# A change to a kernel

A Trainium2 kernel in raw Bass. Each change is traced through the code before it is run; then its result is given, and at the end why.

## The inputs

From the reference program:

~~~python
kernel_name = 'mk_lm_tower_d2_tok_ids512_r4_09aa1a'
~~~

The reference program's inputs, by name, type and shape:

~~~text
x: int32 [4, 512]
L0_tok_glove_tab: float32 [25000, 75]
L0_tok_fast_tab: float32 [25000, 75]
L0_tok_levy_tab: float32 [25000, 75]
L0_tok_W_glove: float32 [128, 75]
L0_tok_b_glove: float32 [128]
L0_tok_W_fast: float32 [128, 75]
L0_tok_b_fast: float32 [128]
L0_tok_W_levy: float32 [128, 75]
L0_tok_b_levy: float32 [128]
L0_tok_gW1_glove: float32 [10, 75]
L0_tok_gb1_glove: float32 [10]
L0_tok_gW2_glove: float32 [1, 10]
L0_tok_gb2_glove: float32 [1]
L0_tok_gW1_fast: float32 [10, 75]
L0_tok_gb1_fast: float32 [10]
L0_tok_gW2_fast: float32 [1, 10]
L0_tok_gb2_fast: float32 [1]
L0_tok_gW1_levy: float32 [10, 75]
L0_tok_gb1_levy: float32 [10]
L0_tok_gW2_levy: float32 [1, 10]
L0_tok_gb2_levy: float32 [1]
L0_attn_qkv_w: float32 [128, 384]
L0_attn_qkv_b: float32 [384]
L0_attn_ln_g: float32 [128]
L0_attn_ln_b: float32 [128]
L0_attn_out_w: float32 [128, 128]
L0_attn_out_b: float32 [128]
L0_ffn_gfc1_w: float32 [128, 128]
L0_ffn_gfc1_b: float32 [128]
L0_ffn_gfc2_w: float32 [8, 128]
L0_ffn_gfc2_b: float32 [8]
L0_ffn_W1: float32 [512, 128]
L0_ffn_b1: float32 [512]
L0_ffn_W2: float32 [128, 512]
L0_ffn_b2: float32 [128]
L0_ffn_ln_g: float32 [128]
L0_ffn_ln_b: float32 [128]
L0_ffn_tv_W1: float32 [8, 512, 128]
L0_ffn_tv_b1: float32 [8, 512]
L0_ffn_tv_W2: float32 [8, 128, 512]
L0_ffn_tv_b2: float32 [8, 128]
L0_ffn_tv_ln_g: float32 [8, 128]
L0_ffn_tv_ln_b: float32 [8, 128]
L1_attn_gamma: float32 [128]
L1_attn_w_qkv: float32 [128, 1536]
L1_attn_b_qkv: float32 [1536]
L1_attn_w_a: float32 [128, 512]
L1_attn_b_a: float32 [512]
L1_attn_w_out: float32 [512, 128]
L1_attn_b_out: float32 [128]
L1_ffn_gate_w: float32 [128, 8]
L1_ffn_w1: float32 [8, 128, 512]
L1_ffn_b1: float32 [8, 512]
L1_ffn_w2: float32 [8, 512, 128]
L1_ffn_b2: float32 [8, 128]
L1_ffn_ln_g: float32 [128]
L1_ffn_ln_b: float32 [128]
~~~

## The kernel

This version passes the check below. Parts that the changes do not touch are left out, as marked.

~~~python
from contextlib import ExitStack
import concourse.bass as bass
from concourse import mybir
ALU = mybir.AluOpType
ACT = mybir.ActivationFunctionType
F32 = mybir.dt.float32
I32 = mybir.dt.int32
X = mybir.AxisListType.X
HALF_PI = 1.5707963267948966
LN_EXP, TANH_SIN, GELU = "natural_log_exp_and_others", "silu_and_others", "gelu_and_others"
P = 128
B, S, D = 4, 512, 128
T = S // P
# ... lines 14 to 17 left out
E, FF = 8, 512
FC = FF // P
J = P // E
HEADS1, HD1 = 8, 64
# ... lines 22 to 27 stand in the diff
FILL = (9, 9, 9, 8, 8)
FILL_W = 3 * XW
PHASES = ((2, 17), (B - 1, 22))
NT = tuple(n for b, n in PHASES)
# ... lines 32 to 43 left out
LN_INV_MAX = 18.420680743952367
STEPS = {
# ... lines 46 to 57 left out
    "C.pe": ["trc", "trs", "kv", "o0", "o1"],
    "C.act": ["qc", "qs"],
    "C.dve": ["kv0", "kv1", "km0", "km1", "den0", "den1", "z", "o0", "o1"],
# ... lines 61 to 82 left out
    "F.dvee": ["e%d" % p for p in range(PAIRS)],
    "F.dves": [x % p for p in range(PAIRS) for x in ("sum%d", "cut%d")],
    "F.dveq": [x % p for p in range(PAIRS) for x in ("q%d", "k%d")],
    "F.pool": ["hb"],
    "F.pe": ["tr"],
    "F.pea": ["a%d" % p for p in range(PAIRS)],
    "F.pev": ["v%d" % t for t in range(T)],
    "F.peq": [x % p for p in range(PAIRS) for x in ("q%d", "k%d")],
    "F.act": ["xT"],
    "F.acte": ["e%d" % p for p in range(PAIRS)],
# ... lines 93 to 101 stand in the diff
    "S.act2": ["s"],
    "G.dve": ["m0", "m1"],
    "G.dve2": ["h"],
    "I.dve": ["st%d" % t for t in range(T)] + ["mv%d" % t for t in range(T)] + ["ve", "vv"] + ["y%d" % t for t in range(T)]
    + ["s1", "s2"] + ["max", "sub", "den", "rden", "p"] + ["top%d" % t for t in range(T)]
    + ["at%d" % t for t in range(T)] + ["is0", "is1"],
# ... lines 108 to 112 left out
    "R.dve": ["m", "w", "xw"] + ["c%d" % t for t in range(T)] + ["rk", "at", "pk", "pr", "pi"],
# ... lines 114 to 119 left out
    "K.dve2": ["y"],
    "K.dve": ["w1"],
    "K.pe": ["up"],
    "K.pe2": ["down"],
# ... lines 124 to 127 left out
    "J.dve2": ["h0", "h1"],
# ... lines 129 to 186 left out
def lm_tower(nc, a, out):
    xs = nc.dram_tensor("dealt", (ROWS, XW), F32, kind="Internal").ap()
    yo = nc.dram_tensor("experts_out", (2 * B * S, D), F32, kind="Internal").ap()
    ctx = ExitStack()
    with ctx:
        def sb(name, shape, dt=F32):
            return ctx.enter_context(nc.sbuf_tensor(name, shape, dt))
# ... lines 194 to 198 left out
        def wait(eng, step, b):
            if b >= 0:
                eng.wait_ge(sem[step.rsplit(".", 1)[0]], count(step, b))
# ... lines 202 to 204 left out
        def did(ins, step, b):
            name = step.rsplit(".", 1)[0]
            emitted[name] = emitted.get(name, 0) + 1
            assert emitted[name] == count(step, b), (step, b, emitted[name])
            ins.then_inc(sem[name], 1)
        def carve(arena, size):
            used = [0]
            def take(shape):
                n = 1
                for k in shape[1:]:
                    n *= k
                view = arena[0:shape[0], used[0]:used[0] + n]
                used[0] += n
                assert used[0] <= size, used[0]
                if len(shape) == 3:
                    view = view.rearrange("p (a b) -> p a b", a=shape[1])
                elif len(shape) == 4:
                    view = view.rearrange("p (a b c) -> p a b c", a=shape[1], b=shape[2])
                return view
            take.used = used
            return take
# ... lines 226 to 228 left out
        def few(name, shape, dt=F32):
            view = place_few(shape)
            return view if dt == F32 else view.bitcast(dt)
# ... lines 232 to 237 left out
        take = carve(arena1, SIZE1)
        e_in = [take([P, T, TABLES * DIM]) for i in range(B)]
        e_sc = [take([P, T, ES]) for i in range(2)]
        e_pr = take([P, T, TABLES * DIM])
        eT1 = [take([P, S]) for i in range(2)]
        eT2 = [take([ES - P, S]) for i in range(2)]
        ht = sb("ht", [P, FC, S])
        w1m = sb("w1m", [P, FF])
        w2m = sb("w2m", [P, FF])
        wide = sb("wide", [P, D])
        junk = ht[:, 0, :]
# ... lines 249 to 255 stand in the diff
        hid = [ht[:, i, :] for i in range(DEEP)]
        rt = few("rt", [P, 4, T, E])
        goal = [few("goal%d" % i, [P, 2, T], I32) for i in range(B)]
        spot = few("spot", [P, T, E])
# ... lines 260 to 267 left out
        before = few("before", [P, B * T + 1, E])
# ... lines 269 to 277 left out
        la = sb("la", [P, PAIRS, S])
        take = carve(la[:].rearrange("p a b -> p (a b)"), PAIRS * S)
        gw1 = take([GATE_H, TABLES, DIM + 1])
        gw2 = take([GATE_H, TABLES])
        gw2b = take([GATE_H, TABLES, P])
        wtok1 = take([P, D])
        wtok2 = take([ES - P, D])
        lnr = take([E + 1, 2 * D])
        lnco = take([E + 1, P])
        gatev = take([P, TABLES, DIM + 1])
# ... lines 288 to 323 left out
        xT_f = sb("xT_f", [P, S])
        mean = xT_f[:, 0:P]
# ... lines 326 to 350 left out
        vv = sb("vv", [P, T, HEADS1 * HD1])
        lb = sb("lb", [P, PAIRS, S])
        kk, qq = la, lb
        yg = [x.rearrange("p (t k c) -> p t k c", k=2, t=T) for x in (
            qkv[:].rearrange("p t c -> p (t c)")[:, 0:2 * T * D], vv[:].rearrange("p t c -> p (t c)")[:, 0:2 * T * D],
# ... lines 356 to 362 stand in the diff
        rw1 = big[:, 0:E * FF].rearrange("p (e f) -> p e f", e=E)
        rw2 = big[:, E * FF:].rearrange("p (e f) -> p e f", e=E)
        ej, ejn = (x[:].rearrange("p t c -> p (t c)")[:, T * XW:T * XW + max(NT) * 2 * E].rearrange("p (n e) -> p n e", e=2 * E)
                   for x in (sq, fs))
# ... lines 367 to 394 left out
        full = rank[:, 2 * P + E:2 * P + E + 2 * E + 1]
        number = rank[:, 2 * P + E + 2 * E + 1:]
        wq = sb("wq", [P, 4 * 512])
        cols = wq[:, 0:S]
        wo1 = sb("wo1", [P, PAIRS, D])
        bq1 = few("bq1", [P, 3, PAIRS])
        nba = few("nba", [P, PAIRS])
        bv1 = sb("bv1", [P, HEADS1 * HD1])
# ... lines 403 to 409 stand in the diff
        eb1 = few("eb1", [P, E, FC])
        eb2 = sb("eb2", [E, D])
        b2e = sb("b2e", [P, E * D])
        rix = few("rix", [P, T, E], mybir.dt.uint32)
        r1 = few("r1", [P, 4, T])
        one = few("one", [P, 1])
        eps = few("eps", [P, 1])
        bank = [ctx.enter_context(nc.psum_tensor("bank%d" % i, [P, S], F32)) for i in range(8)]
        READ = {"T.tr1": "T.act.eT1", "T.tr2": "T.act.eT2", "T.h": "T.acth.h", "T.xT": "T.act.xT",
                "C.trc": "C.act.qc", "C.trs": "C.act.qs", "C.kv": "C.dve.km1", "C.o0": "C.dve.o0",
# ... lines 420 to 426 stand in the diff
        READ.update({"F.a%d" % p: "F.acte.e%d" % p for p in range(PAIRS)})
        READ.update({"F.v%d" % t: "F.dvev.v%d" % t for t in range(T)})
        READ.update({"F.q%d" % p: "F.dveq.q%d" % p for p in range(PAIRS)})
        READ.update({"F.k%d" % p: "F.dveq.k%d" % p for p in range(PAIRS)})
        READ.update({"A.qkv%d" % t: "A.dve.qkv%d" % t for t in range(T)})
        GROUPS = {("T", 3): ["tr1", "tr2"], ("T", 5): ["xT"], ("T", 7): ["h"],
                  ("A", 2): ["qkv%d" % t for t in range(T)],
                  ("C", 0): ["trc", "trs", "kv"], ("C", 2): ["o0", "o1"], ("O", 2): ["tr"], ("O", 4): ["out"],
# ... lines 435 to 441 stand in the diff
            GROUPS["F", 7 + 8 * p] = ["a%d" % p]
            GROUPS["F", 13 + 8 * p] = ["q%d" % p, "k%d" % p]
        def turns(engine):
# ... lines 445 to 449 left out
        ring = [g for s, b, ph in turns("pe") for g in [(s + "." + x, b) for x in GROUPS.get((s, ph), [])]
                if g[0] != "G.tr" or b % T < T - 1]
        for i, (g, b) in enumerate(ring):
            place[g, b] = (bank[i % RING], ring[i - RING] if i >= RING else None)
        def room(pe, g, b):
            at, last = place[g, b]
            if last:
                wait(pe, READ[last[0]], state(last[1]) if last[0] == "G.tr" else last[1])
            else:
                pe.wait_ge(s_banks, 2)
                pe.wait_ge(s_made, 2)
            return at
        def of(g, b):
            return place[g, b][0]
# ... lines 464 to 489 left out
        s_xg = [ctx.enter_context(nc.semaphore("s_xg%d" % q)) for q in range(len(BATCHES))]
        s_yo = [ctx.enter_context(nc.semaphore("s_yo%d" % q)) for q in range(len(BATCHES))]
        s_ew = [ctx.enter_context(nc.semaphore("s_ew%d" % e)) for e in range(E)]
# ... lines 493 to 498 stand in the diff
            for section, b, ph in turns(engine):
                programs[section](b, ph)
        @block.sync
        def _(sp):
# ... lines 503 to 516 left out
            for dst, src in ((wq, a["wq"]), (wo1, a["wo1"]), (bq1, a["bq1"]), (bv1, row("bv1", HEADS1 * HD1)),
                             (bo1, row("bo1", D)), (gam, a["gam"]), (causal, a["causal"])):
                sp.dma_start(dst[:], src).then_inc(s_w2, 16)
            for dst, src in ((gate, a["gate"]), (lngb1, a["lngb1"]), (eb1, a["eb1"]), (eb2, a["eb2"]), (rank, a["rank"]), (ids, a["ids"]),
                             (b2e, a["eb2"].rearrange("e d -> (e d)").rearrange("(o n) -> o n", o=1).to_broadcast([P, E * D]))):
# ... lines 522 to 524 left out
            part = xs.rearrange("r c -> (r c)").rearrange("(p k j) -> p k j", p=P, j=FILL_W)
            for i, n in enumerate(FILL):
                k = sum(FILL[:i])
                sp.dma_start(part[:, k:k + n, :], ones.unsqueeze(1).to_broadcast([P, n, FILL_W])).then_inc(s_zero, 16)
            sp.dma_start(yo.rearrange("(b p x) d -> b p x d", b=B, p=P)[B - 1], zeros.unsqueeze(1).to_broadcast([P, 2 * T, D]))\
              .then_inc(s_zero, 16)
            def section_X(q, ph):
# ... lines 532 to 539 left out
                if FIRST[f] + j == LATE:
                    wait(sp, "F.pea.a%d" % (PAIRS - 1), B - 1)
                    wait(sp, "F.pev.v%d" % (T - 1), B - 1)
                    wait(sp, "F.peq.k%d" % (PAIRS - 1), B - 1)
                    sp.dma_start(cols, row("cols", S)).then_inc(s_cols, 16)
                for t in range(j, j + m):
                    at = sp.value_load(off[f][0:1, t:t + 1], min_val=0, max_val=E * CAP)
                    sp.dma_start(tiles(f, t, 1)[:, 0, :], xs[bass.ds(at, P), :]).then_inc(s_xg[q], 16)
            def section_M(b, ph):
                if b == 0:
# ... lines 550 to 553 left out
                    wait(sp, "G.pe3.out", B * T - 1)
# ... lines 555 to 560 left out
            def section_U(b, ph):
                if b < B - 1:
                    wait(sp, "Y.dve.h1", b)
                    part = slice(0, T)
                else:
                    wait(sp, "J.dve2.h%d" % ph, 0)
                    part = slice(ph * T // 2, (ph + 1) * T // 2)
                sp.dma_start(out[b * S:(b + 1) * S, :].rearrange("(t p) d -> p t d", p=P)[:, part],
                             h[:, b * T:(b + 1) * T, :][:, part]).then_inc(s_out, 16)
# ... lines 570 to 572 left out
        def _(pool):
            def gather(b):
                for t in range(T):
                    pool.indirect_dma_start(
                        e_in[b][:, t, :], None, a["tables"],
                        bass.IndirectOffsetOnAxis(ap=idx[:, b * T + t:b * T + t + 1], axis=0)).then_inc(s_gather[b], 16)
# ... lines 579 to 653 left out
            def section_I(b, ph):
                i = b % 2
                if ph == 1:
                    wait(pool, "I.dve.vv", b)
# ... lines 658 to 669 left out
            def section_W(n, ph):
                f, j = OF_TILE[n]
                wait(pool, "K.dve2.y", n)
                at = tiles(f, j, 1)[:, 0, :]
# ... lines 674 to 679 left out
        def _(pe):
# ... lines 681 to 729 left out
            def section_C(b, ph):
# ... lines 731 to 747 left out
                if ph == 2:
                    for n in range(2):
# ... lines 750 to 752 left out
                        for j in range(2):
                            t = 2 * n + j
                            at = p[:, j * (D + HEADS0):(j + 1) * (D + HEADS0)]
# ... lines 756 to 758 left out
            def section_O(b, ph):
                i = b % 2
                if ph == 2:
                    p = room(pe, "O.tr", b)
                    wait(pe, "C.dve.o1", b)
# ... lines 764 to 782 left out
            def section_H(b, ph):
# ... lines 784 to 794 left out
                if ph in (4, 6):
# ... lines 796 to 798 left out
                    for r in range(2):
                        for c in range(4):
                            last = pe.matmul(p[2 * J * c:2 * J * (c + 1), :], selg[i][:, r, :], w[:, 2 * c + r, :],
                                             start=(r == 0), stop=(r == 1), skip_group_check=True)
                    did(last, "H.pe." + name, b)
                if ph == 4:
                    p = room(pe, "H.b", b)
# ... lines 806 to 809 left out
            def section_E(b, ph):
                if ph < 2:
                    for c in (2 * ph, 2 * ph + 1):
                        p = room(pe, "E.up%d" % c, b)
                        wait(pe, "H.dve.b1", b)
                        did(pe.matmul(p[:], w1m[:, c * P:(c + 1) * P], xT_d[:], start=True, stop=True), "E.pe.up%d" % c, b)
                if ph == 3:
                    p = room(pe, "E.down", b)
                    wait(pe, "H.dve.w2", b)
                    for c in range(FC):
                        wait(pe, "E.act.ht%d" % c, b)
                        for t in range(T):
                            last = pe.matmul(p[:, t * P:(t + 1) * P], ht[:, c, t * P:(t + 1) * P],
                                             w2m[:, c * D:(c + 1) * D], start=(c == 0 and t == 0), stop=(c == FC - 1),
                                             skip_group_check=True)
                    did(last, "E.pe.down", b)
            def section_F(b, ph):
                i = b % 2
                if ph == 3:
                    p = room(pe, "F.tr", b)
# ... lines 830 to 832 left out
                    did(last, "F.pe.tr", b)
                if ph == 5:
                    if b == 0:
                        pe.wait_ge(s_w2, 16 * 7)
# ... lines 837 to 844 stand in the diff
                        if b == 0:
                            pe.wait_ge(s_w2, 16 * 7)
                        p = room(pe, "F.a%d" % j, b)
                        wait(pe, "F.act.xT", b)
                        did(pe.matmul(p[:], wq[:, 3 * 512 + j * P:3 * 512 + (j + 1) * P], xT_f[:], start=True, stop=True),
                            "F.pea.a%d" % j, b)
                    if (ph - 7) % 8 == 6:
# ... lines 852 to 873 stand in the diff
                    for j in range(PAIRS):
# ... lines 875 to 895 stand in the diff
                    wait(pe, "S.act.kt", state(n))
                    wait(pe, "S.act2.s", state(n) - 1)
                    for j in range(PAIRS):
                        last = pe.matmul(bank[7][:, j * P:(j + 1) * P], kt[state(n) % 2][:, j, :], vv[:, c, j * P:(j + 1) * P],
                                         start=(c == 0 and j == 0), stop=True, skip_group_check=True)
# ... lines 901 to 907 stand in the diff
            def section_I(b, ph):
                if ph == 3:
                    p = room(pe, "I.tr", b)
# ... lines 911 to 914 left out
                if ph == 5:
                    p = room(pe, "I.lg", b)
# ... lines 917 to 920 left out
            def section_R(b, ph):
                if ph == 1:
                    p = room(pe, "R.cnt", b)
# ... lines 924 to 927 left out
            def section_Q(q, ph):
                g, j0, m = BATCHES[q]
                if ph == 0:
                    p = room(pe, "Q.tr", q)
# ... lines 932 to 935 left out
            def section_K(n, ph):
                g, j = OF_TILE[n]
                if ph == 1:
                    p = room(pe, "K.up", n)
# ... lines 940 to 956 left out
            def section_J(i, ph):
# ... lines 958 to 962 left out
                wait(pe, "K.dve2.y", n)
                for t in range(T):
                    last = pe.matmul(bank[7][:, t * P:(t + 1) * P], onto[i % SPOTS][:, t * P:(t + 1) * P],
                                     tiles(g, j, 1)[:, 0, 0:D], start=(i == 0 and t == 0), stop=(n == TILES - 1),
                                     skip_group_check=True)
# ... lines 968 to 975 left out
        def _(act):
# ... lines 977 to 989 left out
            act.activation(wide[:], wo0[:], ACT.Copy, scale=lngb0[:, 0:1]).then_inc(s_raw, 1)
            act.wait_ge(s_fold, 1)
            act.activation(wqkv0[:], bank[5][:, 0:3 * D], ACT.Copy).then_inc(s_made, 1)
            act.wait_ge(s_fold, 2)
            act.activation(wo0[:], bank[4][:, 0:D], ACT.Copy).then_inc(s_made, 1)
# ... lines 995 to 1019 left out
            def section_B(b, ph):
                qk = qkv[:, :, 0:2 * D]
# ... lines 1022 to 1036 left out
                if ph == 4:
# ... lines 1038 to 1041 left out
                    wait(act, "C.pe.o1", b - 1)
# ... lines 1043 to 1093 left out
            def section_F(b, ph):
                if ph == 1:
                    inverse_root("F", b, ve_f[:], 0.0, low[:], rstd_f[:])
                if ph == 4:
                    if b == 0:
                        act.wait_ge(s_w2, 16 * 7)
                        act.activation(gam2[:], gam[:], ACT.Copy, scale=float(D) ** 0.5).then_inc(s_gam, 1)
                        act.activation(nba[:], bq1[:, 2, :], ACT.Copy, scale=-1.0).then_inc(s_gam, 1)
                        act.wait_ge(s_gam, 2)
                    wait(act, "F.pe.tr", b)
                    wait(act, "F.pev.v3", b - 1)
                    wait(act, "F.peq.k3", b - 1)
                    did(act.activation(xT_f[:], of("F.tr", b)[:], ACT.Copy, scale=gam2[:]), "F.act.xT", b)
                if ph >= 7:
                    j, step = (ph - 7) // 8, (ph - 7) % 8
                    if step == 1:
                        tables(LN_EXP)
                        wait(act, "F.pea.a%d" % j, b)
                        if b:
                            wait(act, "S.pe.tr", state((b - 1) * T + 2))
                            wait(act, "G.pe.qk1", (b - 1) * T + 3)
                        did(act.activation(la[:, j, :], of("F.a%d" % j, b)[:], ACT.Exp, scale=-1.0, bias=nba[:, j:j + 1]),
                            "F.acte.e%d" % j, b)
                    if step == 3:
                        tables(LN_EXP)
                        wait(act, "F.dvee.e%d" % j, b)
                        did(act.activation(la[:, j, :], la[:, j, :], ACT.Ln, bias=one[:]), "F.actl.l%d" % j, b)
                    if step == 5:
                        tables(LN_EXP)
                        wait(act, "F.dves.cut%d" % j, b)
                        did(act.activation(lb[:, j, :], lb[:, j, :], ACT.Exp, scale=-1.0), "F.actc.cum%d" % j, b)
                        did(act.activation(la[:, j, :], la[:, j, :], ACT.Exp), "F.actc.inv%d" % j, b)
            def section_G(n, ph):
                k, c = n % 2, n % T
                if ph == 3 and c < T - 1:
                    if n == 0:
                        wait(act, "T.peh.h", B - 1)
                    wait(act, "S.pe.tr", state(n))
                    wait(act, "S.pe2.kv", state(n) - 2)
                    did(act.activation(kt[state(n) % 2][:].rearrange("p a b -> p (a b)"), of("G.tr", n)[:], ACT.Copy),
                        "S.act.kt", state(n))
# ... lines 1135 to 1141 stand in the diff
                    did(act.activation(ss[k][:].rearrange("p a b -> p (a b)"), bank[7][:], ACT.Copy, scale=HD1 ** -0.5),
                        "S.act2.s", state(n))
            def section_I(b, ph):
                if ph == 4:
# ... lines 1146 to 1149 left out
                    did(act.activation(xT_i[:], of("I.tr", b)[:], ACT.Identity, bias=lngb1[:, 1:2], scale=lngb1[:, 0:1]),
# ... lines 1151 to 1161 left out
            def section_Q(q, ph):
                g, j0, m = BATCHES[q]
                if ph == 1:
                    wait(act, "Q.pe.tr", q)
                    did(act.activation(tiles(g, j0, m)[:, :, 0:D],
                                       of("Q.tr", q)[:, 0:m * P].rearrange("p (j d) -> p j d", j=m),
                                       ACT.Identity, bias=lngb1[:, 1:2], scale=lngb1[:, 0:1]), "Q.act.x", q)
            def section_K(n, ph):
                g, j = OF_TILE[n]
                if ph == 2:
# ... lines 1172 to 1175 left out
                    wait(act, "K.pe2.down", n - DEEP)
# ... lines 1177 to 1193 left out
        def _(dve):
            dve.wait_ge(s_wtok, 16 * 6)
            dve.tensor_copy(gw2b[:], gw2[:].unsqueeze(2).to_broadcast([GATE_H, TABLES, P])).then_inc(s_gw2b, 1)
# ... lines 1197 to 1219 left out
            dve.tensor_copy(gb[:], lngb0[:, 1:2].to_broadcast([P, P])).then_inc(s_raw, 1)
# ... lines 1221 to 1267 left out
            def section_B(b, ph):
                qk = qkv[:, :, 0:2 * D].rearrange("p t (g c) -> p t g c", c=HD0)
# ... lines 1270 to 1296 left out
            def section_C(b, ph):
                i = b % 2
                if ph == 1:
                    wait(dve, "C.pe.kv", b)
                    wait(dve, "C.pe.o1", b - 1)
# ... lines 1302 to 1308 left out
                if ph == 3:
                    part = [of("C.o%d" % n, b)[:, 0:2 * (D + HEADS0)].rearrange("p (t c) -> p t c", t=2) for n in range(2)]
# ... lines 1311 to 1323 left out
            def section_O(b, ph):
                i = b % 2
                if ph == 0:
                    wait(dve, "C.dve.o1", b)
# ... lines 1328 to 1367 left out
            def section_E(b, ph):
                hb = h[:, b * T:(b + 1) * T, :]
                if ph == 4:
# ... lines 1371 to 1376 left out
                    for t in range(T):
                        did(dve.scalar_tensor_tensor(res[:, t, :], res[:, t, :], mv_e[:, t, 0:1], lnw[:, 0, :],
                                                     ALU.subtract, ALU.mult), "E.dve.g%d" % t, b)
                if ph == 6:
                    wait(dve, "E.actr.rstd", b)
                    wait(dve, "D.pool.hb", b)
                    for t in range(T):
                        wait(dve, "E.dve.g%d" % t, b)
                        ht_ = h[:, b * T + t, :]
                        did(dve.scalar_tensor_tensor(ht_, res[:, t, :], rstd_e[:, t:t + 1], ht_, ALU.mult, ALU.add),
                            "E.dve.h%d" % t, b)
            def section_F(b, ph):
                i = b % 2
                hb = h[:, b * T:(b + 1) * T, :]
                if ph == 0:
                    wait(dve, "E.dve.h3", b)
                    statistics("F", b, hb, stat_f, mv_f)
                    did(dve.tensor_scalar(low[:], mv_f[:, :, 1], EPS, 1e-24, ALU.add, ALU.mult), "F.dve.lo", b)
                    wait(dve, "F.dve.lo", b)
                    did(dve.scalar_tensor_tensor(ve_f[:], mv_f[:, :, 1], float(D), low[:], ALU.mult, ALU.max),
# ... lines 1397 to 1400 left out
                if ph == 6:
                    if b == 0:
                        dve.wait_ge(s_w2, 16 * 7)
                    wait(dve, "G.pe2.av", (b - 1) * T + 3)
                    for t in range(T):
                        wait(dve, "F.pev.v%d" % t, b)
                        did(dve.tensor_tensor(vv[:, t, :], of("F.v%d" % t, b)[:], bv1[:], ALU.add), "F.dvev.v%d" % t, b)
                if ph >= 7:
                    j, step = (ph - 7) // 8, (ph - 7) % 8
                    if step == 2:
                        wait(dve, "F.acte.e%d" % j, b)
                        did(dve.tensor_scalar(la[:, j, :], la[:, j, :], 1e10, None, ALU.min), "F.dvee.e%d" % j, b)
                    if step == 4:
                        wait(dve, "G.pe2.av", (b - 1) * T + 3)
                        wait(dve, "F.actl.l%d" % j, b)
# ... lines 1416 to 1422 stand in the diff
                        did(dve.scalar_tensor_tensor(qq[:, j, :], of("F.q%d" % j, b)[:], bq1[:, 0, j:j + 1], lb[:, j, :],
                                                     ALU.add, ALU.mult), "F.dveq.q%d" % j, b)
                        wait(dve, "F.actc.inv%d" % j, b)
                        wait(dve, "F.peq.k%d" % j, b)
                        did(dve.scalar_tensor_tensor(kk[:, j, :], of("F.k%d" % j, b)[:], bq1[:, 1, j:j + 1], la[:, j, :],
                                                     ALU.add, ALU.mult), "F.dveq.k%d" % j, b)
            def section_G(n, ph):
                if ph == 1:
                    if n == 0:
                        wait(dve, "T.peh.h", B - 1)
# ... lines 1433 to 1440 stand in the diff
                    did(dve.tensor_tensor(h[:, n, :], h[:, n, :], of("G.out", n)[:, 0:D], ALU.add), "G.dve2.h", n)
            def section_I(b, ph):
                i = b % 2
                hb = h[:, b * T:(b + 1) * T, :]
                if ph == 0:
                    wait(dve, "G.dve2.h", b * T + 3)
                    statistics("I", b, hb, stat_i, mv_i)
                    did(dve.tensor_scalar(ve_i[:, 0], mv_i[:, :, 1], EPS, None, ALU.add), "I.dve.ve", b)
                    did(dve.tensor_scalar(ve_i[:, 1], mv_i[:, :, 1], 1.0 + EPS, EPS * EPS, ALU.mult, ALU.add), "I.dve.vv", b)
# ... lines 1450 to 1454 left out
                if ph == 2:
                    wait(dve, "I.pool.rstd", b)
                    for t in range(T):
                        did(dve.tensor_scalar(xy[i][:, :, t, 0:D], hb[:, t, :].unsqueeze(1).to_broadcast([P, 2, D]), mv_i[:, t, 0:1], rstd_i[:, 1, t:t + 1],
                                              ALU.subtract, ALU.mult), "I.dve.y%d" % t, b)
                if ph == 3:
                    wait(dve, "I.actx.x3", b - 1)
                    did(dve.scalar_tensor_tensor(s1_i[:, 1], mv_i[:, :, 0], -1.0, rstd_i[:, 0], ALU.mult, ALU.mult), "I.dve.s1", b)
                    did(dve.tensor_scalar(s1_i[:, 0], rstd_i[:, 0], 1.0, None, ALU.add), "I.dve.s2", b)
                if ph == 6:
                    wait(dve, "I.pe.lg", b)
                    lgt = of("I.lg", b)[:, 0:T * E].rearrange("p (t e) -> p t e", t=T)
                    did(dve.tensor_reduce(r1[:, 0], lgt, X, ALU.max), "I.dve.max", b)
                    wait(dve, "I.dve.max", b)
                    did(dve.tensor_tensor(rt[:, 0], lgt, r1[:, 0].unsqueeze(2).to_broadcast([P, T, E]), ALU.subtract),
# ... lines 1470 to 1490 left out
            def section_R(b, ph):
# ... lines 1492 to 1500 left out
                if ph == 2:
# ... lines 1502 to 1506 left out
                    at = before[:, b * T:(b + 1) * T + 1, :]
# ... lines 1508 to 1516 left out
                    wait(dve, "R.dve.at", b)
# ... lines 1518 to 1607 left out
            def section_K(n, ph):
                g, j = OF_TILE[n]
                if ph == 0:
# ... lines 1611 to 1618 left out
                    if n < WAYS:
                        wait(dve, "C.pe.o1", B - 1)
                    did(dve.tensor_copy(w1s[n % WAYS][:], big[:, bass.ds(e * FF, FF)]), "K.dve.w1", n)
                if ph == 4:
                    wait(dve, "K.pe2.down", n)
# ... lines 1624 to 1640 left out
            def section_J(i, ph):
                if ph == 0:
                    n = LATE + i
                    g, j = OF_TILE[n]
                    if i == 0:
                        dve.wait_ge(s_cols, 16)
                        wait(dve, "G.pe2.av", B * T - 1)
                    dve.wait_ge(s_xg[BATCH_OF[n]], 16 * BATCHES[BATCH_OF[n]][2])
                    wait(dve, "J.pe.sum", i - SPOTS)
                    at = tiles(g, j, 1)[:, 0, :]
                    did(dve.tensor_scalar(onto[i % SPOTS], cols, at[:, D + 1:D + 2], at[:, D + 2:D + 3],
                                          ALU.is_equal, ALU.mult), "J.dve.place", i)
                if ph == 2:
# ... lines 1654 to 1656 left out
                    for k in range(2):
                        part = slice(k * S // 2, (k + 1) * S // 2)
# ... lines 1659 to 1663 left out
def lay(i):
    import numpy as np
    def col(x):
        return np.asarray(x).reshape(-1, P).T
    a = {}
    a["idx"] = np.asarray(i["x"]).reshape(B * T, P).T
    names = ("glove", "fast", "levy")
    a["tables"] = np.concatenate([np.asarray(i["L0_tok_%s_tab" % n]) for n in names], axis=1)
    a["gw1"] = np.stack([np.concatenate([i["L0_tok_gW1_" + n], np.asarray(i["L0_tok_gb1_" + n])[:, None]], axis=1)
                         for n in names], axis=1)
    a["gw2"] = np.stack([np.asarray(i["L0_tok_gW2_" + n])[0] for n in names], axis=1)
    a["gb2"] = np.concatenate([i["L0_tok_gb2_" + n] for n in names])
    a["wtok"] = np.concatenate([np.asarray(i["L0_tok_W_" + n]).T for n in names]
                               + [np.asarray(i["L0_tok_b_" + n])[None] for n in names])
# ... lines 1678 to 1681 left out
    a["lngb0"] = np.stack([i["L0_attn_ln_g"], i["L0_attn_ln_b"]], axis=1)
    f = {k[7:]: np.asarray(v) for k, v in i.items() if k.startswith("L0_ffn_")}
    a["g1t"] = f["gfc1_w"].T
    a["g2r"] = np.repeat(f["gfc2_w"].T, J, axis=1)
    a["gcol"] = np.stack([f["gfc1_b"], np.repeat(f["gfc2_b"], J)], axis=1)
    a["w1t"] = f["W1"].T
    a["w2t"] = f["W2"].T.reshape(FC, P, D).transpose(1, 0, 2).reshape(P, FC * D)
    a["tv1"] = f["tv_W1"].transpose(0, 2, 1).reshape(E, D // J, J, FF).transpose(0, 2, 1, 3).reshape(P, D // J, FF)
    a["tv2"] = f["tv_W2"].transpose(0, 2, 1).reshape(E, FC, P // J, J, D).transpose(0, 3, 2, 1, 4).reshape(P, P // J, FC * D)
# ... lines 1691 to 1694 left out
    sel = np.zeros((P, 2, 2 * J), np.float32)
    for p in range(P):
        for r in range(2):
            sel[p, r, J * r + p % J] = 1
    a["sel"] = sel
    a["lnr"] = np.concatenate([np.concatenate([f["tv_ln_g"], f["tv_ln_b"]], axis=1),
                               np.concatenate([f["ln_g"], f["ln_b"]])[None]])
# ... lines 1702 to 1713 stand in the diff
    a["eb1"] = m["b1"].reshape(E, FC, P).transpose(2, 0, 1)
    a["eb2"] = m["b2"]
    a["rank"] = np.concatenate([np.triu(np.ones((P, P), np.float32), 1), np.ones((P, P), np.float32)]
                               + [np.tile(np.arange(n, dtype=np.float32) * k, (P, 1))
                                  for n, k in ((E, 1), (2 * E + 1, P), (max(NT), 1))], axis=1).astype(np.float32)
    a["ids"] = np.arange(2 * B * S, dtype=np.int32).reshape(B, P, T, 2).transpose(1, 0, 3, 2)
    a["cols"] = np.arange(2, 2 + S, dtype=np.float32)
    spots = np.broadcast_to(a["cols"].reshape(T, P).T[:, None, None, :], (P, B, 2, T))
    a["ids"] = np.stack([a["ids"], np.ascontiguousarray(spots).view(np.int32)], axis=4)
    a["ew1"] = m["w1"].transpose(1, 0, 2)
    a["ew2"] = m["w2"].reshape(E, FC, P, D).transpose(2, 0, 1, 3).reshape(P, E, FC * D)
    return {k: np.ascontiguousarray(v) for k, v in a.items()}
def kernel(**inputs):
    import numpy as np
# ... lines 1728 to 1736 left out
    return np.asarray(got.results[0]["out"]).reshape(B, S, D)
~~~

## The check

Each version is built for the chip and then run in the instruction-level simulator with its race detector on. The run must end, and the outputs must be finite and agree with the reference within bounds. A version can fail by a data race, a semaphore race, a deadlock, NaN or inf, wrong values, a read of memory that it has not written, or a refusal by the build. The simulator fills memory that was never written with NaN and refuses most reads of bytes that still belong to an earlier tile.

## Change 1, to the kernel above

~~~diff
--- before.py
+++ after.py
@@ -22,6 +22,8 @@
 PAIRS = HEADS1 * HD1 // P
 EPS = 1e-5
 LN_MERGE = 0.03
+HALF = P // 2
+SIMW = P + HALF
 CAP = B * S
 ROWS = E * CAP + P
 XW = D + 3
@@ -93,9 +95,9 @@
     "F.actl": ["l%d" % p for p in range(PAIRS)],
     "F.actc": [x % p for p in range(PAIRS) for x in ("cum%d", "inv%d")],
     "G.pe": ["qk0", "qk1"],
-    "G.pe2": ["av"],
+    "G.pe2": ["low", "old", "av"],
     "G.pe3": ["out"],
-    "G.act": ["o"],
+    "G.act": ["o0", "o1"],
     "S.pe": ["tr"],
     "S.pe2": ["kv"],
     "S.act": ["kt"],
@@ -249,7 +251,8 @@
         gb = sb("gb", [P, P])
         take = carve(arena1, SIZE1)
         kt = [take([P, PAIRS, P]) for i in range(2)]
-        sim = [take([P, 2, PAIRS, P]) for i in range(2)]
+        spare = [take([P, 2 * S]) for i in range(2)]
+        sim = [x[:, 0:2 * 2 * SIMW].rearrange("p (m g c) -> p m g c", m=2, g=2) for x in spare]
         oc = [take([P, PAIRS, P]) for i in range(2)]
         ss = [take([P, PAIRS, P]) for i in range(2)]
         xg0 = take([P, OWN, XW])
@@ -356,7 +359,7 @@
             vv[:].rearrange("p t c -> p (t c)")[:, 2 * T * D:], la[:].rearrange("p a b -> p (a b)")[:, 0:2 * T * D])]
         ones = w1s[0][:, 0:FILL_W]
         zeros = w1s[1][:, 0:D]
-        onto = [x[:].rearrange("p a b c -> p (a b c)")[:, i * S:(i + 1) * S] for x in sim for i in range(2)]
+        onto = [x[:, i * S:(i + 1) * S] for x in spare for i in range(2)]
         big = sb("big", [P, 2 * E * FF])
         tv1 = big[:, 0:E * FF].rearrange("p (i f) -> p i f", i=E)
         tv2 = big[:, E * FF:].rearrange("p (i f) -> p i f", i=E)
@@ -403,7 +406,7 @@
         bo1 = sb("bo1", [P, D])
         gam = few("gam", [P, 1])
         gam2 = few("gam2", [P, 1])
-        causal = sb("causal", [P, P])
+        causal = few("causal", [P, SIMW])
         low = few("low", [P, T])
         gate = few("gate", [P, E])
         lngb1 = few("lngb1", [P, 2])
@@ -420,7 +423,7 @@
                 "C.o1": "C.dve.o1", "O.tr": "O.act.oT", "O.out": "O.dve.h3",
                 "D.tr": "D.act.xT", "H.gh": "H.act.gh", "H.g": "H.dve.g", "H.w1": "H.dve.w1", "H.w2": "H.dve.w2",
                 "H.b": "H.dve.b2", "E.down": "E.dve.res", "F.tr": "F.act.xT", "G.tr": "S.act.kt",
-                "G.qk0": "G.dve.m0", "G.qk1": "G.dve.m1", "G.av": "G.act.o", "G.out": "G.dve2.h",
+                "G.qk0": "G.dve.m0", "G.qk1": "G.dve.m1", "G.av0": "G.act.o0", "G.av1": "G.act.o1", "G.out": "G.dve2.h",
                 "I.tr": "I.act.xT", "I.lg": "I.dve.sub", "R.cnt": "R.dve.rk", "Q.tr": "Q.act.x",
                 "K.up": "K.dve2.y"}
         READ.update({"E.up%d" % c: "E.act.ht%d" % c for c in range(FC)})
@@ -435,7 +438,7 @@
                   ("D", 3): ["tr"], ("H", 0): ["gh"], ("H", 2): ["g"], ("H", 4): ["w1", "b"], ("H", 6): ["w2"],
                   ("E", 0): ["up0", "up1"], ("E", 1): ["up2", "up3"], ("E", 3): ["down"],
                   ("F", 3): ["tr"], ("F", 5): ["v%d" % t for t in range(T)],
-                  ("G", 0): ["qk0", "qk1"], ("G", 2): ["tr"], ("G", 4): ["av"], ("G", 8): ["out"],
+                  ("G", 0): ["qk0", "qk1"], ("G", 2): ["tr"], ("G", 4): ["av0", "av1"], ("G", 8): ["out"],
                   ("I", 3): ["tr"], ("I", 5): ["lg"],
                   ("R", 1): ["cnt"], ("Q", 0): ["tr"], ("K", 1): ["up"]}
         for p in range(PAIRS):
@@ -493,6 +496,10 @@
         s_yg = [ctx.enter_context(nc.semaphore("s_yg%d" % b)) for b in range(B + 1)]
         s_out = ctx.enter_context(nc.semaphore("s_out"))
         block = ctx.enter_context(nc.Block())
+        side = [slice(0, HALF), slice(HALF, P)]
+        def halves(tokens, j):
+            view = tokens.rearrange("p (c h t) -> p c h t", c=T, h=2)
+            return view[:, :, ::-1] if j % 2 else view
         def row(name, n):
             return a[name].rearrange("(o n) -> o n", o=1).to_broadcast([P, n])
         def each(engine, programs):
@@ -837,8 +844,13 @@
                     for t in range(T):
                         p = room(pe, "F.v%d" % t, b)
                         wait(pe, "F.act.xT", b)
-                        did(pe.matmul(p[:], xT_f[:, t * P:(t + 1) * P], wq[:, 2 * 512:3 * 512], start=True, stop=True),
-                            "F.pev.v%d" % t, b)
+                        for k in range(2):
+                            for half in range(2):
+                                last = pe.matmul(p[side[half ^ k], :].rearrange("p (g k c) -> p k g c", g=2, k=2)[:, k],
+                                                 xT_f[:, t * P + half * HALF:t * P + (half + 1) * HALF],
+                                                 wq[:, 2 * 512:3 * 512].rearrange("p (g k c) -> p k g c", g=2, k=2)[:, k],
+                                                 start=True, stop=True)
+                        did(last, "F.pev.v%d" % t, b)
                 if ph >= 7:
                     j = (ph - 7) // 8
                     if (ph - 7) % 8 == 0:
@@ -852,22 +864,28 @@
                         for at, name in enumerate("qk"):
                             p = room(pe, "F.%s%d" % (name, j), b)
                             wait(pe, "F.act.xT", b)
-                            did(pe.matmul(p[:], wq[:, at * 512 + j * P:at * 512 + (j + 1) * P], xT_f[:], start=True, stop=True),
-                                "F.peq.%s%d" % (name, j), b)
+                            did(pe.matmul(halves(p[:], 0), wq[:, at * 512 + j * P:at * 512 + (j + 1) * P],
+                                          halves(xT_f[:], at * j), start=True, stop=True), "F.peq.%s%d" % (name, j), b)
             def section_G(n, ph):
                 b, c = n // T, n % T
                 k = n % 2
                 tk = slice(c * P, (c + 1) * P)
+                low, high = slice(c * P, c * P + HALF), slice(c * P + HALF, (c + 1) * P)
                 if ph == 0:
                     half = [room(pe, "G.qk%d" % m, n) for m in range(2)]
-                    for j in range(PAIRS):
-                        wait(pe, "F.dveq.k%d" % j, b)
-                        for m in range(2):
-                            rows = slice(m * HD1, (m + 1) * HD1)
-                            last = pe.matmul(half[m][:, j * P:(j + 1) * P], kk[rows, j, tk], qq[rows, j, tk],
-                                             start=True, stop=True)
-                            if j == PAIRS - 1:
-                                did(last, "G.pe.qk%d" % m, n)
+                    for g in range(2):
+                        at = g * SIMW
+                        for j in (2 * g, 2 * g + 1):
+                            wait(pe, "F.dveq.k%d" % j, b)
+                            for m in range(2):
+                                pe.matmul(half[m][side[j % 2], at:at + P], kk[side[m], j, (low, high)[j % 2]], qq[side[m], j, tk],
+                                          start=True, stop=True)
+                        for j in (2 * g, 2 * g + 1):
+                            for m in range(2):
+                                last = pe.matmul(half[m][side[1 - j % 2], at + P:at + SIMW], kk[side[m], j, (high, low)[j % 2]],
+                                                 qq[side[m], j, high], start=True, stop=True)
+                                if j == PAIRS - 1:
+                                    did(last, "G.pe.qk%d" % m, n)
                 if ph == 2 and c < T - 1:
                     p = room(pe, "G.tr", n)
                     wait(pe, "F.dveq.k3", b)
@@ -875,21 +893,51 @@
                         last = pe.transpose(p[:, j * P:(j + 1) * P], kk[:, j, tk], ident[:])
                     did(last, "S.pe.tr", state(n))
                 if ph == 4:
-                    p = room(pe, "G.av", n)
+                    part = [room(pe, "G.av%d" % i, n) for i in range(2)]
+                    def new_low(j, m):
+                        g, r = j // 2, j % 2
+                        return pe.matmul(part[r][side[m ^ r], g * P:(g + 1) * P],
+                                         vv[side[r], c, (2 * j + m) * HD1:(2 * j + m + 1) * HD1], sim[k][side[r], m, g, 0:P],
+                                         start=(g == 0), stop=False, skip_group_check=True)
+                    def new_high(j, m):
+                        g, r = j // 2, j % 2
+                        return pe.matmul(part[r][side[m ^ r], g * P + HALF:(g + 1) * P],
+                                         vv[side[1 - r], c, (2 * j + m) * HD1:(2 * j + m + 1) * HD1],
+                                         sim[k][side[1 - r], m, g, P:SIMW], start=False, stop=True, skip_group_check=True)
+                    def old(j, m):
+                        g, r = j // 2, j % 2
+                        return pe.matmul(part[r][side[m ^ r], g * P:(g + 1) * P],
+                                         ss[(n - 1) % 2][side[m], j, side[m]], qq[side[m], j, tk],
+                                         start=False, stop=False, skip_group_check=True)
                     wait(pe, "F.dvev.v3", b)
                     wait(pe, "G.dve.m1", n)
-                    for j in range(PAIRS):
-                        for m in range(2):
-                            last = pe.matmul(p[m * HD1:(m + 1) * HD1, j * P:(j + 1) * P],
-                                             vv[:, c, (2 * j + m) * HD1:(2 * j + m + 1) * HD1], sim[k][:, m, j, :],
-                                             start=(j == 0), stop=(c == 0), skip_group_check=True)
+                    for g in range(2):
+                        new_low(2 * g, 1)
+                        last = new_low(2 * g + 1, 0)
+                        if g == 1:
+                            did(last, "G.pe2.low", n)
+                        new_low(2 * g, 0)
+                        new_low(2 * g + 1, 1)
                     if c:
                         wait(pe, "S.act2.s", state(n - 1))
-                        for j in range(PAIRS):
-                            for m in range(2):
-                                rows = slice(m * HD1, (m + 1) * HD1)
-                                last = pe.matmul(p[rows, j * P:(j + 1) * P], ss[(n - 1) % 2][rows, j, rows],
-                                                 qq[rows, j, tk], start=False, stop=True, skip_group_check=True)
+                        for g in range(2):
+                            old(2 * g, 0)
+                            last = old(2 * g + 1, 1)
+                        did(last, "G.pe2.old", n)
+                    wait(pe, "G.pe2.low", n)
+                    for g in range(2 if c else 0):
+                        old(2 * g + 1, 0)
+                        old(2 * g, 1)
+                    for g in range(2):
+                        new_high(2 * g, 1)
+                        last = new_high(2 * g + 1, 0)
+                    if c == 0:
+                        did(last, "G.pe2.old", n)
+                    else:
+                        wait(pe, "G.pe2.old", n)
+                    for g in range(2):
+                        new_high(2 * g, 0)
+                        last = new_high(2 * g + 1, 1)
                     did(last, "G.pe2.av", n)
                 if ph == 5 and c < T - 1:
                     wait(pe, "F.dvev.v3", b)
@@ -901,7 +949,7 @@
                     did(last, "S.pe2.kv", state(n))
                 if ph == 8:
                     p = room(pe, "G.out", n)
-                    wait(pe, "G.act.o", n)
+                    wait(pe, "G.act.o1", n)
                     for j in range(PAIRS):
                         last = pe.matmul(p[:, 0:D], oc[k][:, j, :], wo1[:, j, :], start=(j == 0), stop=(j == PAIRS - 1))
                     did(last, "G.pe3.out", n)
@@ -1135,7 +1183,10 @@
                 if ph == 6:
                     wait(act, "G.pe2.av", n)
                     wait(act, "G.pe3.out", n - 2)
-                    did(act.activation(oc[k][:].rearrange("p a b -> p (a b)"), of("G.av", n)[:], ACT.Copy), "G.act.o", n)
+                    for i in range(2):
+                        did(act.activation(oc[k].rearrange("p (g i) c -> p i g c", i=2)[:, i],
+                                           of("G.av%d" % i, n)[:, 0:2 * P].rearrange("p (g c) -> p g c", g=2), ACT.Copy),
+                            "G.act.o%d" % i, n)
                 if ph == 7 and c < T - 1:
                     wait(act, "S.pe2.kv", state(n))
                     wait(act, "G.pe2.av", n - 1)
@@ -1416,7 +1467,8 @@
                         did(dve.tensor_tensor_scan(lb[:, j, :], la[:, j, :], la[:, j, :], 0.0, ALU.add, ALU.bypass),
                             "F.dves.sum%d" % j, b)
                         wait(dve, "F.dves.sum%d" % j, b)
-                        did(dve.tensor_scalar(la[:, j, :], lb[:, j, :], LN_INV_MAX, None, ALU.min), "F.dves.cut%d" % j, b)
+                        did(dve.tensor_scalar(halves(la[:, j, :], j), halves(lb[:, j, :], 0), LN_INV_MAX, None, ALU.min),
+                            "F.dves.cut%d" % j, b)
                     if step == 7:
                         wait(dve, "F.actc.cum%d" % j, b)
                         wait(dve, "F.peq.q%d" % j, b)
@@ -1433,8 +1485,9 @@
                     wait(dve, "G.pe2.av", n - 2)
                     for m in range(2):
                         wait(dve, "G.pe.qk%d" % m, n)
-                        did(dve.tensor_tensor(sim[n % 2][:, m], of("G.qk%d" % m, n)[:].rearrange("p (a b) -> p a b", a=PAIRS),
-                                              causal[:].unsqueeze(1).to_broadcast([P, PAIRS, P]), ALU.mult), "G.dve.m%d" % m, n)
+                        did(dve.tensor_tensor(sim[n % 2][:, m],
+                                              of("G.qk%d" % m, n)[:, 0:2 * SIMW].rearrange("p (g c) -> p g c", g=2),
+                                              causal[:].unsqueeze(1).to_broadcast([P, 2, SIMW]), ALU.mult), "G.dve.m%d" % m, n)
                 if ph == 9:
                     wait(dve, "G.pe3.out", n)
                     wait(dve, "F.pool.hb", n // T)
@@ -1702,12 +1755,15 @@
     g = {k[8:]: np.asarray(v) for k, v in i.items() if k.startswith("L1_attn_")}
     inner = HEADS1 * HD1
     a["wq"] = np.concatenate([g["w_qkv"], g["w_a"]], axis=1)
-    a["wo1"] = g["w_out"].reshape(PAIRS, P, D).transpose(1, 0, 2)
+    wo1 = g["w_out"].reshape(PAIRS, P, D).transpose(1, 0, 2).copy()
+    wo1[:, 1::2] = np.roll(wo1[:, 1::2], HALF, axis=0)
+    a["wo1"] = wo1
     a["bq1"] = np.stack([col(g["b_qkv"][0:inner]), col(g["b_qkv"][inner:2 * inner]), col(g["b_a"])], axis=1)
     a["bv1"] = g["b_qkv"][2 * inner:]
     a["bo1"] = g["b_out"]
     a["gam"] = g["gamma"].reshape(P, 1)
-    a["causal"] = np.triu(np.full((P, P), HD1 ** -0.5, np.float32))
+    low = np.triu(np.full((HALF, P), HD1 ** -0.5, np.float32))
+    a["causal"] = np.tile(np.concatenate([low, low[:, 0:HALF]], axis=1), (2, 1))
     m = {k[7:]: np.asarray(v) for k, v in i.items() if k.startswith("L1_ffn_")}
     a["gate"] = m["gate_w"]
     a["lngb1"] = np.stack([m["ln_g"], m["ln_b"]], axis=1)
~~~

### Trace

**Step 1, hunks in order.**
- `HALF`=64 and `SIMW`=192 are added.
- `G.pe2` becomes `low, old, av`, and `G.act` becomes `o0, o1`.
- `sim` becomes a view of `spare` (two of [P,1024]), and `onto` reads `spare`.
- `causal` moves to `few`, with 192 columns.
- `READ` and `GROUPS` replace `G.av` by `av0, av1`, so the ring gains one bank per chunk.
- `side` and `halves` are added.
- `F.v`, `F.q` and `F.k` matmuls change layout.
- `G` phases 0, 4, 6 and 8 are rewritten.
- The `cut` write goes through `halves`.
- The mask multiply covers [P,2,192].
- `lay` rolls `wo1` for odd pairs and rebuilds `causal`.

**Step 2, space and names.** Is `spare` the same size as the old `sim`? Old: 2·4·128 = 1024 words; new: 2·S = 1024. The view takes 2·2·192 = 768 of them, and `onto` slices 0:512 and 512:1024, as before. `causal` adds 192 words to the `few` arena while its `sb` goes. That arena's size line is left out, so its assertion cannot be evaluated. In `section_G`, `low, high = slice(...)` is local and hides the `low` buffer only there, where the buffer is not used.

**Step 3, semaphore counts.** `did` asserts emission order. Per chunk `G.pe2` must give low, old, av.
- For c=0: `low` on `new_low(3,0)`, `old` on `new_high(3,0)`, then `av`.
- For c=1..3: `low`, then `old` on `old(3,1)`, then `av`.

Three per chunk in both cases, matching the table. `G.act` emits o0 then o1, and output phase 8 waits on `G.act.o1`, which both follows and counts o0.

**Step 4, do the swapped halves agree?** Take j=1. `halves(xT_f[:], at * j)` reverses the two 64-token halves for k (at=1), not for q (at=0). `cut` writes `halves(la[:, j, :], j)` from an unswapped `lb`, so `la` is swapped as well. `kk[:,1]` is therefore swapped throughout, and `qq` is not.

For chunk c, low keys of an odd pair sit in the `high` columns, and phase 0 selects `(low, high)[j % 2]` = `high`. They land on `side[1]`. High keys come from `(high, low)[1]` = `low`, on `side[0]`. The mask is a 64×128 upper triangle beside its first 64 columns, tiled over both sides: it fits either order.

`F.v` with k=1, half=0 writes `side[0 ^ 1]` = side 1, so `vv` is swapped for odd pairs as well. The transpose of `kk` gives `kt` rows swapped; the state product sums over tokens with `vv` in the same order, so it stays right.

**Step 5, output layout.** `part[r][side[m ^ r]]` swaps the two heads for r=1. `oc` is filled by `(g i) -> i g`, so j=2g+i. `np.roll(wo1[:, 1::2], HALF, axis=0)` swaps the matching weight rows. The values agree.

**Step 6, written bits in phase 4.** Each bank × side pair gets one `start=True`, at g=0: (0,1) is bank r0 side 1; (1,0) is r1 side 1; (0,0) is r0 side 0; (1,1) is r1 side 0. At g=1 the columns 128:256 have clear bits and are overwritten. `old` and `new_high` then add. `F.v` clears a side twice, but nothing accumulates there, which the Trainium skill's PSUM page allows: a clear touches bits, not data.

**Step 7, operand legality.** Stationary and moving operands start on the same side: `kk[side[m]]` with `qq[side[m]]`, `vv[side[r]]` with `sim[..side[r]]`, `ss[side[m]]` with `qq[side[m]]`. The mask multiply has one PSUM input. In phase 0, bank `half[m]` is written only from row tile m, so no two row tiles meet there.

**Step 8, row tiles in phase 4.** The PSUM page says different row tiles must not write one bank at the same time, that software must order them, and that within one bank × quadrant such writes raise the collision. Row tiles: `new_low` uses `side[r]`, `old` uses `side[m]`, `new_high` uses `side[1 - r]`.

For c=1: bank r0 side 1 gets `new_low(0,1)` and `new_low(2,1)` from row tile 0, then `old(0,1)` from row tile 1. Is that ordered? `did(last, "G.pe2.low", n)` follows `new_low(2,1)` on `new_low(3,0)`, and `wait(pe, "G.pe2.low", n)` precedes the crossing. Bank r1 side 1 is served the same way.

Side 0 of r0 gets `new_low(0,0)`, `new_low(2,0)`, `old(0,0)`, `old(2,0)` from row tile 0, then `new_high(0,0)` from row tile 1. `old` is raised on `old(3,1)` after all these, and `wait(pe, "G.pe2.old", n)` precedes. Every crossing for c>0 has a semaphore.

**Step 9, the same for c=0 (n=0, 4, 8, 12).** The issue order is: (0,1), (1,0), (0,0), (1,1), (2,1), (3,0) with `low`, then `new_low(2,0)`, `new_low(3,1)`; wait `low`; `new_high` (0,1), (1,0), (2,1), (3,0) with `old`; then `new_high` (0,0), (1,1), (2,0), (3,1).

What orders `new_low(2,0)` before `new_high(2,0)`? The first writes bank r0, side 0, columns 128:256 from row tile 0. The second adds into columns 192:256 of the same bank and side from row tile 1. `new_low(2,0)` is issued after the `low` increment, so the `low` wait does not cover it. The `old` wait stands in the `else:` of `if c == 0:` and is skipped. `new_low(3,1)` (bank r1, row tile 1) against `new_high(1,1)` and `new_high(3,1)` (row tile 0) is open alike.

The tensor-engine page does state that MATMULs start and end in program order, and six instructions separate the pair, so a real overlap in time may be unlikely. The PSUM page still exempts different row tiles from relying on the queue. No semaphore closes this pair, while the c>0 path has one for the very same crossing.

**Step 10, ring.** Two `room` calls in phase 4 instead of one shift later banks. Each waits for the reader of the group `RING` places earlier. The turn order and `RING` are left out; whether a long-held `F.v` bank could now block cannot be seen. No cycle shows in the printed lines.

**Step 11, weighing.** The arithmetic, bits, counts and layouts agree. The only fault met is the unordered pair of row tiles in the first chunk of each sequence, reached at n=0. Left as doubts: the `few` size, the ring, and whether the detector accepts in-order PE completion there. The forecast is a PSUM conflict reported by the race detector.

Verdict before the run: it fails with a data race (chance of passing: 40 in 100).

### Result

The version failed with a data race.

~~~text
PsumBankConflict: PSUM bank conflict (core 0): PE WRITE(bank1) and the earlier PE WRITE(bank1) both use PSUM bank 1, partitions 0-31, and nothing orders them: the earlier instruction is PE instruction #428 and engine PE is only synchronized with PE instructions through #427. PSUM collision: two Tensor Engine matmuls from different row tiles (stationary operands at SBUF partitions 0 and 64, tiling mode 64x64) write the same PSUM bank quadrant (partitions 0-63 and 0-63) without ordering. The PE array runs different row tiles of one tiling mode concurrently; on trn2 this is NRT error 1004 (PSUM_COLLISION) at 4 or more fp32 columns per matmul and silently wrong sums at 1-2 columns.
Prior Instruction I-1835 :  PE Matmult out=[dt.float32@bank1_set+128:[[512, 64], [1, 128]]] in=[dt.float32@arena1_set+1216:[[8657, 64], [1, 128]], dt.float32@vv_set+256:[[2048, 64], [1, 64]]] start_tensor_calc=False stop_tensor_calc=False tile_size=(64, 64) tile_position=(0, 0) 
Current Instruction I-1842 :  PE Matmult out=[dt.float32@bank1_set+64:[[512, 64], [1, 64]]] in=[dt.float32@arena1_set+555200:[[8657, 64], [1, 64]], dt.float32@vv_set+131072:[[2048, 64], [1, 64]]] start_tensor_calc=False stop_tensor_calc=True tile_size=(64, 64) tile_position=(64, 0) 
~~~

## Trying a fix

Step 9 found it: #428, I-1835, is `new_low(2, 0)` from row tile 0; I-1842 is `new_high(0, 0)` from row tile 64, both on bank 1, partitions 0-63. The `low` wait reaches only #427. Chunk zero must also wait for `old`, after raising it.

~~~diff
--- before.py
+++ after.py
@@ -934,6 +934,5 @@
                     if c == 0:
                         did(last, "G.pe2.old", n)
-                    else:
-                        wait(pe, "G.pe2.old", n)
+                    wait(pe, "G.pe2.old", n)
                     for g in range(2):
                         new_high(2 * g, 0)
~~~

For c == 0, `old` rides on `new_high(3, 0)`, issued after `new_low(2, 0)` and `new_low(3, 1)`, so waiting for it orders both before the last four `new_high` calls. The increment precedes its wait, so no deadlock arises, and counts stay at three per chunk. Chunks with c > 0 keep their wait. The remaining risk is a later fault this one hid, such as the low query columns never receiving `stop=True`; a pass is likely. Chance of passing: 88 in 100.

The patched version passed the check.

The run confirms that the unconditional wait satisfies the check; on a chip the patched version was not run. It is a cure: the wait orders every low product before the last four `new_high` at `c == 0`. It asks a little more than needed, since `old` rides on `new_high(3, 0)`: any overlap between the first and the last four `new_high` of that chunk is given up. The missing `stop=True` caused no failure.

## Why change 1 failed

The PSUM page and the message give the rule: writes from different row tiles of one tiling mode into one bank × quadrant need ordering between them, such as a semaphore, even at disjoint columns. The page measures such collisions as error 1004 or silently wrong sums, so the hazard is real on the chip; whether these two would overlap there was not run. Before the change the new products spanned all 128 rows, and the two row tiles of the old-state products wrote opposite sides.

The trace in hindsight. The forecast was right, and step 9 decided it.

One count there is false: "six instructions separate the pair". Between `new_low(2,0)` and `new_high(2,0)` stand seven matmuls: `new_low(3,1)`, four `new_high`, then `new_high(0,0)` and `new_high(1,1)`. The checker met the fault earlier, at `new_high(0,0)`, which step 9 does not list for bank r0.

Step 11's doubt whether the detector accepts in-order PE completion is settled: by itself it does not, across row tiles of one tiling mode on one bank quadrant. The doubts on the `few` size (step 2) and the ring (step 10) rested on left-out lines. The patched version passes with both unchanged, so neither fails the check.

To carry over. Where matmuls from different row tiles of one tiling mode write one PSUM bank quadrant, check on every branch, the first chunk included, that a semaphore raised by the last matmul from one row tile, or by a later matmul, is waited on, directly or through another engine's semaphore, or that an explicit drain stands, before the first write from the other, even at disjoint columns.
